# A change to a kernel

A Trainium2 kernel in raw Bass. Each change is traced through the code before it is run; then its result is given, and at the end why.

## The kernel

This version passes the check below. Parts that the changes do not touch are left out, as marked.

~~~python
import concourse.bass as bass
from concourse import mybir
from contextlib import ExitStack
F32 = mybir.dt.float32
F32R = mybir.dt.float32r
ALU = mybir.AluOpType
ACT = mybir.ActivationFunctionType
class Turn:
    def __init__(self, parity, before, prev, now, loaded, stored, layer0=True, layer1=True,
                 final=True, first0=False, first1=False):
        self.parity = parity
        self.now = now
        self.prev = prev
        self.before = before
        self.loaded = loaded
        self.stored = stored
        self.layer0, self.layer1, self.final = layer0, layer1, final
        self.first0 = first0
        self.first1 = first1
def resnorm_kernel(nc, x, adj, w_se, b_se, conv1_w, bn1_g, bn1_b, bn1_m, bn1_v, conv2_w, bn2_g,
                   bn2_b, bn2_m, bn2_v, w_msg, b_msg, w_ih, b_ih, w_hh, b_hh, W, bW, wai, bai,
                   waj, baj, out):
    G, N, D = x.shape
    P = 128
    C = N // P
    TAPS = conv2_w.shape[2]
    PAD = TAPS // 2
    SE = w_se.shape[0]
    AUG = D + 4
    KU = 4 * SE + 4
    VOFF = 32
    EPS = 1e-5
    ALPHA = 0.2
    SINK = -1e9
    MASKED = -9e15 / ALPHA
    ctx = ExitStack()
    with ctx:
        def sb(name, shape, dt=F32):
            return ctx.enter_context(nc.sbuf_tensor(name, shape, dt))
        def sem(name):
            return ctx.enter_context(nc.semaphore(name))
        ctx.enter_context(nc.allow_non_contiguous_dma("parameter vectors as columns, once"))
        ident = sb("ident", [P, P])
        half_power = sb("half_power", [P, C])
        raw_conv1 = sb("raw_conv1", [P, D])
        raw_conv2 = sb("raw_conv2", [P, D * TAPS])
        EVEN, ODD = TAPS // 2 + 1, TAPS // 2
        raw_sums = sb("raw_sums", [P, ODD, D])
        raw_msg = sb("raw_msg", [P, D])
        raw_se = sb("raw_se", [SE, D])
        raw_ih = sb("raw_ih", [P, 3, 2 * D])
        raw_hh = sb("raw_hh", [P, 3, D])
        raw_W = sb("raw_W", [P, D])
        NW = 1 + ODD + TAPS + 9
        wh = sb("wh", [P, NW, D], F32R)
        wl = sb("wl", [P, NW, D], F32R)
        CONV1, CONV_SUM, CONV2 = 0, 1, 1 + ODD
        IH_CONV, IH_MSG, HH = CONV2 + TAPS, CONV2 + TAPS + 3, CONV2 + TAPS + 6
# ... lines 59 to 72 left out
        att_w = sb("att_w", [P, 2])
# ... lines 74 to 76 left out
        adj_in = sb("adj_in", [P, C, N])
        xT = sb("xT", [P, 2, N])
        xh, xl = sb("xh", [P, N], F32R), sb("xl", [P, N], F32R)
        HALF = N // 2
        HW = HALF + PAD
# ... lines 82 to 84 left out
        x_shared = sb("x_shared", [P, N])
        msg_raw = sb("msg_raw", [P, C, AUG])
        msg = sb("msg", [P, C, D])
        s_sq = sb("s_sq", [P, C, SE])
        sq_a, sq_b = sb("sq_a", [P, C, 1]), sb("sq_b", [P, C, 1])
        uv = sb("uv", [P, C, VOFF + KU])
        U, V = sb("U", [KU, N], F32R), sb("V", [KU, N], F32R)
        E = sb("E", [P, 2, N])
        AT = sb("AT", [P, C, N])
        conv_sum = sb("conv_sum", [P, N])
        xc = sb("xc", [P, N])
        xch, xcl = sb("xch", [P, N], F32R), sb("xcl", [P, N], F32R)
# ... lines 97 to 103 left out
        x1 = sb("x1", [P, 2, C, D])
        x1h, x1l = sb("x1h", [P, N], F32R), sb("x1l", [P, N], F32R)
        z = sb("z", [P, C, AUG])
        AJ, AI = D, D + 1
        no_edge = sb("no_edge", [P, C, N])
        ajm = sb("ajm", [P, C, N])
        amax, u_max, leaky_max = sb("amax", [P, C]), sb("u_max", [P, C]), sb("leaky_max", [P, C])
        neg_max, sink_in, sink = sb("neg_max", [P, C]), sb("sink_in", [P, C]), sb("sink", [P, C])
        ai_small = sb("ai_small", [P, C])
        e_small = sb("e_small", [P, C, N])
        e = sb("e", [P, C, N])
        p = sb("p", [P, C, N])
        row_sum, den, rden = sb("row_sum", [P, C]), sb("den", [P, C]), sb("rden", [P, C])
        pT = sb("pT", [P, C, N])
        oT = sb("oT", [P, N])
        y2 = sb("y2", [P, C, D])
        stats2, mv2 = sb("stats2", [P, C, 6]), sb("mv2", [P, C, 2])
        var_eps2, rstd2 = sb("var_eps2", [P, C]), sb("rstd2", [P, C])
        out_sb = sb("out_sb", [P, C, D])
        bank = [ctx.enter_context(nc.psum_tensor(f"bank{k}", [P, N], F32)) for k in range(8)]
        B_CONV = B_R = bank[0]
        B_Z, B_IN, B_HN = bank[1], bank[2], bank[3]
        B_A, B_B = bank[4], bank[5]
        B_C, B_D = bank[6], bank[7]
        def chunk(ap, c, width=P):
            return ap[:, c * width:(c + 1) * width]
        def pair(b):
            return b[:, 0:2 * AUG].rearrange("p (c f) -> p c f", c=2)
        params_loaded, weights_loaded = sem("params_loaded"), sem("weights_loaded")
# ... lines 133 to 137 left out
        x_loaded, adj_loaded, out_free = sem("x_loaded"), sem("adj_loaded"), sem("out_free")
        s = {n: sem(n) for n in (
            "xT_mm xT_done xh_done xl_done conv1_mm h1_done h_diff_done hho_done hlo_done hhd_done hld_done "
            "msg_mm0 msg_mm1 msg_raw0 msg_raw1 msg_done "
            "uv_sh uv_sl uv_squares uv_sum1 uv_sum uv_sqh uv_sql uv_done uv_mm U_done V_done "
            "dist_mm0 dist_mm1 dist_mm2 dist_mm3 adjT_mm0 adjT_mm1 adjT_mm2 adjT_mm3 "
            "E_done0 E_done1 E_done2 E_done3 AT_done0 AT_done1 AT_done2 AT_done3 "
            "no_edge_done shared_mm x_shared_done conv2_mm conv_sum_done xc_done xch_done xcl_done nmp_mm xnh_done xnl_done "
            "hn_mm xgates_mm conv_gates_mm gates_mm ghb_done tr_done tz_done q1_done q2_done "
            "nn_done x_part_done n_part_done y_done "
            "yT_mm stats_done mv_done var_done rstd_done x1_done x1T_mm x1h_done x1l_done "
            "z_mm0 z_mm1 z_done0 z_done1 ajb_mm ai_small_done "
            "ajm_done0 ajm_done1 ajm_done2 ajm_done3 u_max_done leaky_max_done neg_max_done "
            "sink_in_done sink_done e_small0 e_small1 e_small2 e_small3 e_done0 e_done1 e_done2 "
            "e_done3 p_done0 p_done1 p_done2 p_done3 pT_mm0 pT_mm1 pT_mm2 pT_mm3 "
            "pT_done0 pT_done1 pT_done2 pT_done3 att_mm oT_done o_mm den_done rden_done "
            "y2_done stats2_done mv2_done var2_done rstd2_done out_done").split()}
        x_dram = x.rearrange("g (c p) d -> g p c d", p=P)
        adj_dram = adj.rearrange("g (c p) m -> g p c m", p=P)
        out_dram = out.rearrange("g (c p) d -> g p c d", p=P)
        def column(v):
            return v.rearrange("(p a) -> p a", a=1)
        def row_everywhere(v):
            return v.rearrange("(a n) -> a n", a=1).to_broadcast([P, v.shape[0]])
        def run_turns(eng, turn):
            turn(Turn(0, None, None, 1, 16, None, layer1=False, final=False, first0=True))
            turn(Turn(1, None, 1, 2, 32, None, final=False, first1=True))
            regs = {}
            for name in ("gm1", "g0", "g1", "g2", "s0", "s1", "s2", "s3"):
                regs[name] = eng.alloc_register(name)
            with eng.Fori(2, G, 2) as g:
                for k, name in enumerate(("gm1", "g0", "g1", "g2")):
                    eng.reg_add(regs[name], g, k - 1)
                for k in range(4):
                    eng.reg_mul(regs[f"s{k}"], regs[("gm1", "g0", "g1", "g2")[k]], 16)
                v = {name: eng.snap(r, min_val=1) for name, r in regs.items()}
                turn(Turn(0, v["gm1"], v["g0"], v["g1"], v["s2"], v["s0"]))
                turn(Turn(1, v["g0"], v["g1"], v["g2"], v["s3"], v["s1"]))
            turn(Turn(G % 2, G - 1, G, None, None, 16 * (G - 1), layer0=False))
            turn(Turn((G + 1) % 2, G, None, None, None, 16 * G, layer0=False, layer1=False))
        block = ctx.enter_context(nc.Block())
        @block.sync
        def _(sp):
            sp.dma_start(x_in[:], x_dram[0]).then_inc(x_loaded, 16)
            sp.dma_start(raw_conv1[:], conv1_w.rearrange("o i k -> o (i k)")).then_inc(weights_loaded, 16)
            sp.dma_start(raw_conv2[:], conv2_w.rearrange("o i k -> o (i k)")).then_inc(weights_loaded, 16)
            sp.dma_start(raw_msg[:], w_msg).then_inc(weights_loaded, 16)
            sp.dma_start(raw_se[:], w_se).then_inc(weights_loaded, 16)
            sp.dma_start(raw_ih[:], w_ih.rearrange("(a o) i -> o a i", a=3)).then_inc(weights_loaded, 16)
            sp.dma_start(raw_hh[:], w_hh.rearrange("(a o) i -> o a i", a=3)).then_inc(weights_loaded, 16)
            sp.dma_start(raw_W[:], W).then_inc(weights_loaded, 16)
            sp.dma_start(adj_in[:], adj_dram[0]).then_inc(adj_loaded, 16)
            def load_x(g, here):
                sp.wait_ge(s["xT_mm"], here)
                sp.dma_start(x_in[:], x_dram[g]).then_inc(x_loaded, 16)
            def load_adj(g, here):
                sp.wait_ge(s["adjT_mm3"], here)
                sp.wait_ge(s["no_edge_done"], here)
                sp.dma_start(adj_in[:], adj_dram[g]).then_inc(adj_loaded, 16)
            def store(g, here):
                sp.wait_ge(s["out_done"], here)
                sp.dma_start(out_dram[g], out_sb[:]).then_inc(out_free, 16)
            for g in range(2):
                load_x(g + 1, g + 1)
                load_adj(g + 1, g + 1)
            with sp.Fori(2, G - 1) as g:
                load_x(g + 1, g + 1)
                load_adj(g + 1, g + 1)
                store(g - 2, g - 1)
            store(G - 3, G - 2)
            store(G - 2, G - 1)
            store(G - 1, G)
            sp.wait_ge(out_free, 16 * (G + 1))
        @block.gpsimd
        def _(pool):
# ... lines 213 to 222 left out
            pool.wait_ge(constants_ready, 5)
            pool.memset(uv[:, :, 4 * SE + 2:KU], 1.0).then_inc(constants_ready, 1)
            pool.memset(uv[:, :, VOFF + 4 * SE:VOFF + 4 * SE + 2], -1.0).then_inc(constants_ready, 1)
            pool.wait_ge(weights_loaded, 7 * 16)
            taps = raw_conv2[:].rearrange("p (i k) -> p k i", k=TAPS)
            pool.tensor_tensor(raw_sums[:], taps[:, 0:2 * ODD:2, :], taps[:, 1:2 * ODD:2, :],
                               ALU.add).then_inc(taps_summed, 1)
            pool.wait_ge(setup_dve, 1)
            pool.tensor_tensor(bn_scale[:], bn_tmp[:], half_power[:, 0:2], ALU.pow).then_inc(setup_pow, 1)
            def turn(t):
# ... lines 233 to 243 left out
                    def u_view(a):
                        return uv[:, :, 2 * SE * a:2 * SE * (a + 1)].rearrange("p c (b k) -> p c b k", b=2)
                    def v_view(a):
                        return uv[:, :, VOFF:VOFF + 4 * SE].rearrange("p c (b a k) -> p c b a k", b=2, a=2)[:, :, :, a, :]
                    sv = msg_raw[:, :, D:D + SE]
                    def twice(ap):
                        return ap.rearrange("p c (b k) -> p c b k", b=1).to_broadcast([P, C, 2, SE])
# ... lines 251 to 278 left out
                    pool.tensor_scalar(uv[:, :, VOFF + 4 * SE + 2:VOFF + KU],
                                       uv[:, :, 4 * SE:4 * SE + 2], -1.0, None,
                                       ALU.mult).then_inc(s["uv_done"], 1)
                if t.layer1:
                    pool.wait_ge(s["var_done"], t.prev)
                    pool.tensor_tensor(rstd[:], var_eps[:], half_power[:], ALU.pow).then_inc(s["rstd_done"], 1)
                if t.final:
                    pool.wait_ge(s["var2_done"], t.before)
                    pool.tensor_tensor(rstd2[:], var_eps2[:], half_power[:], ALU.pow).then_inc(s["rstd2_done"], 1)
            run_turns(pool, turn)
        @block.scalar
        def _(act):
            for k, v in enumerate((bn1_g, bn1_b, bn1_m, bn1_v, bn2_g, bn2_b, bn2_m, bn2_v)):
# ... lines 292 to 302 left out
            def turn(t):
                par = t.parity
                def exp_dist(c):
                    act.wait_ge(s[f"dist_mm{c}"], t.now)
                    if c >= 2:
                        act.wait_ge(s[f"AT_done{c - 2}"], t.now)
                    elif not t.first0:
                        act.wait_ge(s[f"AT_done{c + 2}"], t.prev)
                    act.activation(E[:, c % 2, :], B_A[:], ACT.Exp).then_inc(s[f"E_done{c}"], 1)
                def p_out(c):
                    act.wait_ge(s[f"pT_mm{c}"], t.before)
                    act.activation(pT[:, :, c * P:(c + 1) * P], B_D[:].rearrange("p (m n) -> p m n", m=C),
                                   ACT.Copy).then_inc(s[f"pT_done{c}"], 1)
                if t.layer1:
                    act.wait_ge(s["hn_mm"], t.prev)
                    act.wait_ge(params_ready, 1)
# ... lines 319 to 331 left out
                if t.layer1:
# ... lines 333 to 336 left out
                    if not t.first1:
                        act.wait_ge(s["n_part_done"], t.before)
                    act.activation(tz[:], B_Z[:], ACT.Tanh, bias=gru_half[:, 1:2], scale=0.5).then_inc(s["tz_done"], 1)
                if t.final:
                    p_out(0)
                if t.layer0:
                    act.wait_ge(s["conv1_mm"], t.now)
                    act.wait_ge(params_ready, 1)
                    if t.first0:
# ... lines 346 to 356 left out
                    act.activation(hh[:, 0, PAD // 2:PAD // 2 + HALF], h1[:, 3:3 + N:2],
                                   ACT.Copy).then_inc(s["hho_done"], 1)
                if t.final:
                    p_out(2)
                if t.layer1:
                    act.wait_ge(s["q2_done"], t.prev)
                    if not t.first1:
                        act.wait_ge(s["n_part_done"], t.before)
                    act.activation(nn[:], q2[:], ACT.Tanh, bias=gru_bi[:, 2:3]).then_inc(s["nn_done"], 1)
                if t.layer0:
                    act.wait_ge(s["h_diff_done"], t.now)
                    if not t.first0:
                        act.wait_ge(s["conv2_mm"], t.prev)
                        act.wait_ge(s["hld_done"], t.prev)
                    act.activation(hh[:, 1:3, :], h_diff[:], ACT.Copy).then_inc(s["hhd_done"], 1)
                if t.layer0:
                    act.wait_ge(s["msg_raw1"], t.now)
                    if not t.first0:
                        act.wait_ge(s["nmp_mm"], t.prev)
                    act.activation(msg[:], msg_raw[:, :, 0:D], ACT.Relu).then_inc(s["msg_done"], 1)
                if t.final:
                    act.wait_ge(s["att_mm"], t.before)
                    act.activation(oT[:], B_D[:], ACT.Copy).then_inc(s["oT_done"], 1)
                if t.layer0:
                    act.wait_ge(s["uv_mm"], t.now)
# ... lines 382 to 384 left out
                if t.layer1:
                    act.wait_ge(s["x1T_mm"], t.prev)
                    if not t.first1:
                        act.wait_ge(s["z_mm1"], t.before)
                    act.activation(x1h[:], B_C[:], ACT.Copy).then_inc(s["x1h_done"], 1)
                if t.layer0:
                    exp_dist(0)
                    exp_dist(1)
                    exp_dist(2)
                    exp_dist(3)
                if t.layer1:
                    for c in range(C):
                        act.wait_ge(s[f"ajm_done{c}"], t.prev)
                        if c == 0:
                            act.wait_ge(s["ai_small_done"], t.prev)
                        if not t.first1:
                            act.wait_ge(s[f"e_done{c}"], t.before)
                        act.activation(e_small[:, c, :], ajm[:, c, :], ACT.Identity, bias=ai_small[:, c:c + 1],
                                       scale=ALPHA).then_inc(s[f"e_small{c}"], 1)
                if t.layer0:
                    act.wait_ge(s["conv_sum_done"], t.now)
                    if not t.first0:
                        act.wait_ge(s["xcl_done"], t.prev)
                    act.activation(xc[:], conv_sum[:], ACT.Relu, bias=bn_shift[:, 1:2]).then_inc(s["xc_done"], 1)
                if t.layer1:
                    act.wait_ge(s["sink_in_done"], t.prev)
                    if not t.first1:
                        act.wait_ge(s["den_done"], t.before)
                    act.activation(sink[:], sink_in[:], ACT.Exp).then_inc(s["sink_done"], 1)
                    for c in range(C):
                        act.wait_ge(s[f"e_done{c}"], t.prev)
                        if not t.first1:
                            act.wait_ge(s[f"pT_mm{c}"], t.before)
                            if c == 0:
                                act.wait_ge(s["den_done"], t.before)
                        act.activation(p[:, c, :], e[:, c, :], ACT.Exp, bias=neg_max[:, c:c + 1],
                                       accum_out=row_sum[:, c:c + 1]).then_inc(s[f"p_done{c}"], 1)
                        if t.layer0 and c == 1:
                            act.wait_ge(s["nmp_mm"], t.now)
                            if not t.first0:
                                act.wait_ge(s["gates_mm"], t.prev)
# ... lines 426 to 432 left out
        def _(dve):
# ... lines 434 to 473 left out
            def by_parity(ap):
                return ap.rearrange("p (i e) -> p e i", e=2)
            def bias_pair(b):
                return b[:].rearrange("p (c f) -> p c f", c=1).to_broadcast([P, 2, AUG])
            def turn(t):
                par = t.parity
                def mask_AT(c):
                    dve.wait_ge(s[f"E_done{c}"], t.now)
                    dve.wait_ge(s[f"adjT_mm{c}"], t.now)
                    if not t.first0:
                        dve.wait_ge(s["nmp_mm"], t.prev)
                    dve.tensor_tensor(AT[:, c, :], E[:, c % 2, :], (B_B, B_IN)[c % 2][:],
                                      ALU.mult).then_inc(s[f"AT_done{c}"], 1)
                def p_out(c):
                    dve.wait_ge(s[f"pT_mm{c}"], t.before)
                    dve.tensor_copy(pT[:, :, c * P:(c + 1) * P],
                                    B_C[:].rearrange("p (m n) -> p m n", m=C)).then_inc(s[f"pT_done{c}"], 1)
                if t.layer0:
                    dve.wait_ge(s["xh_done"], t.now)
                    dve.wait_ge(s["xT_done"], t.now)
# ... lines 494 to 504 left out
                    dve.tensor_tensor(den[:], row_sum[:], sink[:], ALU.add).then_inc(s["den_done"], 1)
# ... lines 506 to 514 left out
                if t.layer1:
                    dve.wait_ge(s["q1_done"], t.prev)
                    if not t.first1:
                        dve.wait_ge(s["nn_done"], t.before)
                    dve.tensor_tensor(q2[:], q1[:], B_IN[:], ALU.add).then_inc(s["q2_done"], 1)
                if t.final:
                    p_out(1)
                if t.layer1:
                    dve.wait_ge(s["tz_done"], t.prev)
                    if not t.first1:
# ... lines 525 to 527 left out
                if t.layer0:
# ... lines 529 to 532 left out
                    dve.tensor_tensor(hl[:, 0, body], h1[:, 3:3 + N:2], hh[:, 0, body].bitcast(F32),
                                      ALU.subtract).then_inc(s["hlo_done"], 1)
                if t.final:
                    p_out(3)
                if t.layer1:
                    dve.wait_ge(s["nn_done"], t.prev)
                    dve.wait_ge(s["tz_done"], t.prev)
# ... lines 540 to 602 left out
                if t.layer1:
                    for k, b in enumerate((B_C, B_D)):
                        dve.wait_ge(s[f"z_mm{k}"], t.prev)
                        if not t.first1:
                            dve.wait_ge(s["att_mm"], t.before)
                            dve.wait_ge(s["e_done3"], t.before)
                            dve.wait_ge(s["u_max_done"], t.before)
                        dve.tensor_tensor(z[:, 2 * k:2 * k + 2, :], pair(b), bias_pair(z_bias),
                                          ALU.add).then_inc(s[f"z_done{k}"], 1)
                    dve.wait_ge(s["z_done1"], t.prev)
                    if not t.first1:
                        dve.wait_ge(s["e_small3"], t.before)
                    dve.tensor_scalar(ai_small[:], z[:, :, AI], ALPHA, None, ALU.mult).then_inc(s["ai_small_done"], 1)
# ... lines 616 to 647 left out
                if t.layer1:
# ... lines 649 to 659 left out
                    if not t.first1:
                        dve.wait_ge(s["sink_done"], t.before)
                    dve.tensor_scalar(sink_in[:], neg_max[:], SINK, None, ALU.add).then_inc(s["sink_in_done"], 1)
                def leaky(c):
                    dve.wait_ge(s[f"e_small{c}"], t.prev)
                    if not t.first1:
                        dve.wait_ge(s[f"p_done{c}"], t.before)
                    dve.scalar_tensor_tensor(out=e[:, c, :], in0=ajm[:, c, :], scalar=z[:, c, AI:AI + 1],
                                             in1=e_small[:, c, :], op0=ALU.add,
                                             op1=ALU.max).then_inc(s[f"e_done{c}"], 1)
                if t.layer1:
                    leaky(0)
# ... lines 672 to 684 left out
                if t.layer0:
                    dve.wait_ge(s["xnh_done"], t.now)
                    if not t.first0:
                        dve.wait_ge(s["gates_mm"], t.prev)
                    dve.tensor_tensor(xnl[:], B_A[:], xnh[:].bitcast(F32), ALU.subtract).then_inc(s["xnl_done"], 1)
                if t.layer0:
                    dve.wait_ge(adj_loaded, t.loaded)
                    if t.layer1:
                        dve.wait_ge(s["ajm_done3"], t.prev)
                    dve.tensor_scalar(no_edge[:], adj_in[:], 0.0, MASKED, ALU.is_le,
                                      ALU.mult).then_inc(s["no_edge_done"], 1)
            def layer_norm_stats(when, src, ready, stats, mv, var_eps, tag, eps):
                dve.wait_ge(s[ready], when)
                for c in range(C):
                    last = dve.bn_stats(stats[:, c, :], src[:, c * P:(c + 1) * P])
                last.then_inc(s[f"stats{tag}_done"], 1)
                dve.wait_ge(constants_ready, 1)
                dve.wait_ge(s[f"stats{tag}_done"], when)
                for c in range(C):
                    last = dve.bn_aggr(mv[:, c, :], stats[:, c, :])
                last.then_inc(s[f"mv{tag}_done"], 1)
                dve.wait_ge(s[f"mv{tag}_done"], when)
                dve.tensor_scalar(var_eps[:], mv[:, :, 1], eps, None, ALU.add).then_inc(s[f"var{tag}_done"], 1)
            run_turns(dve, turn)
        @block.tensor
        def _(pe):
            def three(out, w, r, start, stop):
                pe.matmul(out, w[0], r[0], start=start, stop=False)
                pe.matmul(out, w[0], r[1], start=False, stop=False)
                return pe.matmul(out, w[1], r[0], start=False, stop=stop)
            def weight(k):
                return wh[:, k, :], wl[:, k, :]
            conv2_by_tap = raw_conv2[:].rearrange("p (i k) -> p i k", k=TAPS)
            raws = [raw_conv1[:]] + [raw_sums[:, a, :] for a in range(ODD)] + [conv2_by_tap[:, :, k] for k in range(TAPS)] \
                + [raw_ih[:, a, 0:D] for a in range(3)] + [raw_ih[:, a, D:2 * D] for a in range(3)] \
                + [raw_hh[:, a, :] for a in range(3)]
            pe.wait_ge(constants_ready, 1)
            pe.wait_ge(weights_loaded, 7 * 16)
            pe.wait_ge(params_loaded, 18 * 16)
            pe.transpose(B_C[:, 0:D], raw_msg[:], ident[:])
            pe.transpose(B_C[:, D:D + SE], raw_se[:], ident[0:SE, 0:SE])
            pe.transpose(B_C[:, 256:256 + D], raw_W[:], ident[:])
            pe.matmul(B_C[:, 256 + D:256 + D + 2], raw_W[:], att_w[:], start=True, stop=True)
            pe.matmul(B_D[:, 0:2], bW_col[:].to_broadcast([P, P]), att_w[:], start=True,
                      stop=True).then_inc(att_folded, 1)
            pe.wait_ge(taps_summed, 1)
            for k, raw in enumerate(raws):
# ... lines 732 to 738 left out
            CONVS = 3 * EVEN - 1
            X, XC, XN = (xh, xl), (xch, xcl), (xnh, xnl)
            def full(pr):
                return pr[0][:], pr[1][:]
            def turn(t):
                par = t.parity
                def conv2(first, end):
                    for k in range(first, end):
                        a, part = k % EVEN, k // EVEN
                        if k == EVEN:
                            pe.wait_ge(s["hld_done"], t.now)
                        w = ((CONV_SUM + a if a < ODD else CONV2 + TAPS - 1), CONV2 + 2 * a, CONV2 + 2 * a + 1)[part]
                        last = three((B_Z[:, 0:HALF], B_CONV[:, 0:HALF], B_CONV[:, HALF:N])[part], weight(w),
                                     (hh[:, part, a:a + HALF], hl[:, part, a:a + HALF]),
                                     a == 0, a == (EVEN, EVEN, ODD)[part] - 1)
                        if k == EVEN - 1:
                            last.then_inc(s["shared_mm"], 1)
                    if end == CONVS:
                        last.then_inc(s["conv2_mm"], 1)
# ... lines 758 to 775 left out
                def p_turn(c):
                    b = B_D if c % 2 == 0 else B_C
                    pe.wait_ge(s[f"p_done{c}"], t.before)
                    if c >= 2:
                        pe.wait_ge(s[f"pT_done{c - 2}"], t.before)
                    for m in range(C):
                        last = pe.transpose(chunk(b, m), p[:, c, m * P:(m + 1) * P], ident[:])
                    last.then_inc(s[f"pT_mm{c}"], 1)
                if t.layer0:
                    pe.wait_ge(x_loaded, t.loaded)
# ... lines 786 to 823 left out
                if t.layer1:
                    pe.wait_ge(s["y_done"], t.prev)
                    if t.final:
                        pe.wait_ge(s["pT_done3"], t.before)
                    for c in range(C):
                        last = pe.transpose(chunk(B_C, c), y[:, c * P:(c + 1) * P], ident[:])
                    last.then_inc(s["yT_mm"], 1)
                if t.final:
                    pe.wait_ge(s["pT_done2"], t.before)
                    pe.wait_ge(s["pT_done3"], t.before)
                    for c in range(C):
                        last = pe.matmul(B_D[:], z[:, c, 0:D], pT[:, c, :], start=(c == 0), stop=(c == C - 1))
                    last.then_inc(s["att_mm"], 1)
                if t.layer0:
                    conv2(4, 9)
# ... lines 839 to 878 left out
                if t.layer0:
                    conv2(17, 19)
                    dist_adj(3)
                    conv2(19, CONVS)
                    pe.wait_ge(s["x_shared_done"], t.now)
                    three(B_Z[:], weight(HH + 1), full(X), True, False)
                    pe.wait_ge(s["msg_done"], t.now)
                    pe.wait_ge(s["AT_done3"], t.now)
                    for c in range(C):
                        last = pe.matmul(B_A[:], msg[:, c, :], AT[:, c, :], start=(c == 0), stop=(c == C - 1))
                    last.then_inc(s["nmp_mm"], 1)
                    pe.wait_ge(s["conv_sum_done"], t.now)
                    three(B_R[:], weight(HH), full(X), True, False).then_inc(s["xgates_mm"], 1)
                    pe.wait_ge(s["xcl_done"], t.now)
                    three(B_Z[:], weight(IH_CONV + 1), full(XC), False, False)
# ... lines 894 to 896 left out
_IN = ['x', 'adj', 'L0_gnn_w_se', 'L0_gnn_b_se', 'L0_gnn_conv1_w', 'L0_gnn_bn1_g', 'L0_gnn_bn1_b',
# ... lines 898 to 901 left out
def kernel(**inputs):
# ... lines 903 to 908 left out
    for name in _IN:
        a = _np.ascontiguousarray(inputs[name])
        arrays[f"in_{name}_dram"] = a
        args.append(nc.dram_tensor(f"in_{name}_dram", a.shape, _mybir.dt.from_np(a.dtype),
                                   kind="ExternalInput").ap())
    out = nc.dram_tensor("out_dram", inputs["x"].shape, _mybir.dt.float32, kind="ExternalOutput").ap()
# ... lines 915 to 918 left out
~~~

## The check

Each version is built for the chip and then run in the instruction-level simulator with its race detector on. The run must end, and the outputs must be finite and agree with the reference within bounds. A version can fail by a data race, a semaphore race, a deadlock, NaN or inf, wrong values, a read of memory that it has not written, or a refusal by the build. The simulator fills memory that was never written with NaN and refuses most reads of bytes that still belong to an earlier tile.

## Change 1, to the kernel above

~~~diff
--- before.py
+++ after.py
@@ -42,15 +42,18 @@
         ctx.enter_context(nc.allow_non_contiguous_dma("parameter vectors as columns, once"))
         ident = sb("ident", [P, P])
         half_power = sb("half_power", [P, C])
-        raw_conv1 = sb("raw_conv1", [P, D])
-        raw_conv2 = sb("raw_conv2", [P, D * TAPS])
+        masked = sb("masked", [P, 2, C, N])
+        no_edge, ajm = masked[:, 0, :, :], masked[:, 1, :, :]
+        mask_words = masked[:].rearrange("p a c n -> p (a c n)")
+        scores = sb("scores", [P, C, N])
+        score_words = scores[:].rearrange("p c n -> p (c n)")
         EVEN, ODD = TAPS // 2 + 1, TAPS // 2
-        raw_sums = sb("raw_sums", [P, ODD, D])
-        raw_msg = sb("raw_msg", [P, D])
-        raw_se = sb("raw_se", [SE, D])
-        raw_ih = sb("raw_ih", [P, 3, 2 * D])
-        raw_hh = sb("raw_hh", [P, 3, D])
-        raw_W = sb("raw_W", [P, D])
+        raw_conv2 = mask_words[:, 0:D * TAPS]
+        raw_sums = mask_words[:, D * TAPS:D * (TAPS + ODD)].rearrange("p (a o) -> p a o", a=ODD)
+        raw_conv1, raw_msg, raw_W = (score_words[:, k * D:(k + 1) * D] for k in range(3))
+        raw_se = score_words[0:SE, 3 * D:4 * D]
+        raw_ih = score_words[:, 4 * D:10 * D].rearrange("p (a i) -> p a i", a=3)
+        raw_hh = score_words[:, 10 * D:13 * D].rearrange("p (a i) -> p a i", a=3)
         NW = 1 + ODD + TAPS + 9
         wh = sb("wh", [P, NW, D], F32R)
         wl = sb("wl", [P, NW, D], F32R)
@@ -85,12 +88,14 @@
         x_shared = sb("x_shared", [P, N])
         msg_raw = sb("msg_raw", [P, C, AUG])
         msg = sb("msg", [P, C, D])
+        msgh, msgl = sb("msgh", [P, C, D], F32R), sb("msgl", [P, C, D], F32R)
         s_sq = sb("s_sq", [P, C, SE])
         sq_a, sq_b = sb("sq_a", [P, C, 1]), sb("sq_b", [P, C, 1])
         uv = sb("uv", [P, C, VOFF + KU])
         U, V = sb("U", [KU, N], F32R), sb("V", [KU, N], F32R)
         E = sb("E", [P, 2, N])
-        AT = sb("AT", [P, C, N])
+        AT = sb("AT", [P, 2, N])
+        ATh, ATl = sb("ATh", [P, C, N], F32R), sb("ATl", [P, C, N], F32R)
         conv_sum = sb("conv_sum", [P, N])
         xc = sb("xc", [P, N])
         xch, xcl = sb("xch", [P, N], F32R), sb("xcl", [P, N], F32R)
@@ -104,17 +109,13 @@
         x1 = sb("x1", [P, 2, C, D])
         x1h, x1l = sb("x1h", [P, N], F32R), sb("x1l", [P, N], F32R)
         z = sb("z", [P, C, AUG])
+        zh, zl = sb("zh", [P, C, D], F32R), sb("zl", [P, C, D], F32R)
         AJ, AI = D, D + 1
-        no_edge = sb("no_edge", [P, C, N])
-        ajm = sb("ajm", [P, C, N])
         amax, u_max, leaky_max = sb("amax", [P, C]), sb("u_max", [P, C]), sb("leaky_max", [P, C])
         neg_max, sink_in, sink = sb("neg_max", [P, C]), sb("sink_in", [P, C]), sb("sink", [P, C])
         ai_small = sb("ai_small", [P, C])
-        e_small = sb("e_small", [P, C, N])
-        e = sb("e", [P, C, N])
-        p = sb("p", [P, C, N])
+        pTh, pTl = sb("pTh", [P, C, N], F32R), sb("pTl", [P, C, N], F32R)
         row_sum, den, rden = sb("row_sum", [P, C]), sb("den", [P, C]), sb("rden", [P, C])
-        pT = sb("pT", [P, C, N])
         oT = sb("oT", [P, N])
         y2 = sb("y2", [P, C, D])
         stats2, mv2 = sb("stats2", [P, C, 6]), sb("mv2", [P, C, 2])
@@ -138,19 +139,19 @@
         x_loaded, adj_loaded, out_free = sem("x_loaded"), sem("adj_loaded"), sem("out_free")
         s = {n: sem(n) for n in (
             "xT_mm xT_done xh_done xl_done conv1_mm h1_done h_diff_done hho_done hlo_done hhd_done hld_done "
-            "msg_mm0 msg_mm1 msg_raw0 msg_raw1 msg_done "
+            "msg_mm0 msg_mm1 msg_raw0 msg_raw1 msg_done msgh_done msgl_done "
             "uv_sh uv_sl uv_squares uv_sum1 uv_sum uv_sqh uv_sql uv_done uv_mm U_done V_done "
             "dist_mm0 dist_mm1 dist_mm2 dist_mm3 adjT_mm0 adjT_mm1 adjT_mm2 adjT_mm3 "
-            "E_done0 E_done1 E_done2 E_done3 AT_done0 AT_done1 AT_done2 AT_done3 "
+            "E_done0 E_done1 E_done2 E_done3 AT_done0 AT_done1 AT_done2 AT_done3 ATh_done0 ATh_done1 ATh_done2 ATh_done3 ATl_done0 ATl_done1 ATl_done2 ATl_done3 "
             "no_edge_done shared_mm x_shared_done conv2_mm conv_sum_done xc_done xch_done xcl_done nmp_mm xnh_done xnl_done "
             "hn_mm xgates_mm conv_gates_mm gates_mm ghb_done tr_done tz_done q1_done q2_done "
             "nn_done x_part_done n_part_done y_done "
             "yT_mm stats_done mv_done var_done rstd_done x1_done x1T_mm x1h_done x1l_done "
-            "z_mm0 z_mm1 z_done0 z_done1 ajb_mm ai_small_done "
+            "z_mm0 z_mm1 z_done0 z_done1 zh_done zl_done ajb_mm ai_small_done "
             "ajm_done0 ajm_done1 ajm_done2 ajm_done3 u_max_done leaky_max_done neg_max_done "
             "sink_in_done sink_done e_small0 e_small1 e_small2 e_small3 e_done0 e_done1 e_done2 "
             "e_done3 p_done0 p_done1 p_done2 p_done3 pT_mm0 pT_mm1 pT_mm2 pT_mm3 "
-            "pT_done0 pT_done1 pT_done2 pT_done3 att_mm oT_done o_mm den_done rden_done "
+            "pTh_done0 pTh_done1 pTh_done2 pTh_done3 pTl_done0 pTl_done1 pTl_done2 pTl_done3 att_mm oT_done o_mm den_done rden_done "
             "y2_done stats2_done mv2_done var2_done rstd2_done out_done").split()}
         x_dram = x.rearrange("g (c p) d -> g p c d", p=P)
         adj_dram = adj.rearrange("g (c p) m -> g p c m", p=P)
@@ -179,13 +180,13 @@
         @block.sync
         def _(sp):
             sp.dma_start(x_in[:], x_dram[0]).then_inc(x_loaded, 16)
-            sp.dma_start(raw_conv1[:], conv1_w.rearrange("o i k -> o (i k)")).then_inc(weights_loaded, 16)
-            sp.dma_start(raw_conv2[:], conv2_w.rearrange("o i k -> o (i k)")).then_inc(weights_loaded, 16)
-            sp.dma_start(raw_msg[:], w_msg).then_inc(weights_loaded, 16)
-            sp.dma_start(raw_se[:], w_se).then_inc(weights_loaded, 16)
-            sp.dma_start(raw_ih[:], w_ih.rearrange("(a o) i -> o a i", a=3)).then_inc(weights_loaded, 16)
-            sp.dma_start(raw_hh[:], w_hh.rearrange("(a o) i -> o a i", a=3)).then_inc(weights_loaded, 16)
-            sp.dma_start(raw_W[:], W).then_inc(weights_loaded, 16)
+            sp.dma_start(raw_conv1, conv1_w.rearrange("o i k -> o (i k)")).then_inc(weights_loaded, 16)
+            sp.dma_start(raw_conv2, conv2_w.rearrange("o i k -> o (i k)")).then_inc(weights_loaded, 16)
+            sp.dma_start(raw_msg, w_msg).then_inc(weights_loaded, 16)
+            sp.dma_start(raw_se, w_se).then_inc(weights_loaded, 16)
+            sp.dma_start(raw_ih, w_ih.rearrange("(a o) i -> o a i", a=3)).then_inc(weights_loaded, 16)
+            sp.dma_start(raw_hh, w_hh.rearrange("(a o) i -> o a i", a=3)).then_inc(weights_loaded, 16)
+            sp.dma_start(raw_W, W).then_inc(weights_loaded, 16)
             sp.dma_start(adj_in[:], adj_dram[0]).then_inc(adj_loaded, 16)
             def load_x(g, here):
                 sp.wait_ge(s["xT_mm"], here)
@@ -224,8 +225,8 @@
             pool.memset(uv[:, :, 4 * SE + 2:KU], 1.0).then_inc(constants_ready, 1)
             pool.memset(uv[:, :, VOFF + 4 * SE:VOFF + 4 * SE + 2], -1.0).then_inc(constants_ready, 1)
             pool.wait_ge(weights_loaded, 7 * 16)
-            taps = raw_conv2[:].rearrange("p (i k) -> p k i", k=TAPS)
-            pool.tensor_tensor(raw_sums[:], taps[:, 0:2 * ODD:2, :], taps[:, 1:2 * ODD:2, :],
+            taps = raw_conv2.rearrange("p (i k) -> p k i", k=TAPS)
+            pool.tensor_tensor(raw_sums, taps[:, 0:2 * ODD:2, :], taps[:, 1:2 * ODD:2, :],
                                ALU.add).then_inc(taps_summed, 1)
             pool.wait_ge(setup_dve, 1)
             pool.tensor_tensor(bn_scale[:], bn_tmp[:], half_power[:, 0:2], ALU.pow).then_inc(setup_pow, 1)
@@ -279,12 +280,34 @@
                     pool.tensor_scalar(uv[:, :, VOFF + 4 * SE + 2:VOFF + KU],
                                        uv[:, :, 4 * SE:4 * SE + 2], -1.0, None,
                                        ALU.mult).then_inc(s["uv_done"], 1)
+                def AT_low(c):
+                    pool.wait_ge(s[f"ATh_done{c}"], t.now)
+                    if not t.first0:
+                        pool.wait_ge(s["nmp_mm"], t.prev)
+                    pool.tensor_tensor(ATl[:, c, :], AT[:, c % 2, :], ATh[:, c, :].bitcast(F32),
+                                       ALU.subtract).then_inc(s[f"ATl_done{c}"], 1)
                 if t.layer1:
                     pool.wait_ge(s["var_done"], t.prev)
                     pool.tensor_tensor(rstd[:], var_eps[:], half_power[:], ALU.pow).then_inc(s["rstd_done"], 1)
+                if t.layer0:
+                    pool.wait_ge(s["msgh_done"], t.now)
+                    if not t.first0:
+                        pool.wait_ge(s["nmp_mm"], t.prev)
+                    pool.tensor_tensor(msgl[:], msg[:], msgh[:].bitcast(F32), ALU.subtract).then_inc(s["msgl_done"], 1)
+                    AT_low(0)
                 if t.final:
                     pool.wait_ge(s["var2_done"], t.before)
                     pool.tensor_tensor(rstd2[:], var_eps2[:], half_power[:], ALU.pow).then_inc(s["rstd2_done"], 1)
+                if t.layer0:
+                    AT_low(1)
+                if t.layer1:
+                    pool.wait_ge(s["zh_done"], t.prev)
+                    if not t.first1:
+                        pool.wait_ge(s["att_mm"], t.before)
+                    pool.tensor_tensor(zl[:], z[:, :, 0:D], zh[:].bitcast(F32), ALU.subtract).then_inc(s["zl_done"], 1)
+                if t.layer0:
+                    AT_low(2)
+                    AT_low(3)
             run_turns(pool, turn)
         @block.scalar
         def _(act):
@@ -311,8 +334,14 @@
                     act.activation(E[:, c % 2, :], B_A[:], ACT.Exp).then_inc(s[f"E_done{c}"], 1)
                 def p_out(c):
                     act.wait_ge(s[f"pT_mm{c}"], t.before)
-                    act.activation(pT[:, :, c * P:(c + 1) * P], B_D[:].rearrange("p (m n) -> p m n", m=C),
-                                   ACT.Copy).then_inc(s[f"pT_done{c}"], 1)
+                    act.activation(pTh[:, :, c * P:(c + 1) * P],
+                                   (B_D, B_C)[c % 2][:].rearrange("p (m n) -> p m n", m=C),
+                                   ACT.Copy).then_inc(s[f"pTh_done{c}"], 1)
+                def AT_high(c):
+                    act.wait_ge(s[f"AT_done{c}"], t.now)
+                    if not t.first0:
+                        act.wait_ge(s["nmp_mm"], t.prev)
+                    act.activation(ATh[:, c, :], AT[:, c % 2, :], ACT.Copy).then_inc(s[f"ATh_done{c}"], 1)
                 if t.layer1:
                     act.wait_ge(s["hn_mm"], t.prev)
                     act.wait_ge(params_ready, 1)
@@ -339,6 +368,7 @@
                     act.activation(tz[:], B_Z[:], ACT.Tanh, bias=gru_half[:, 1:2], scale=0.5).then_inc(s["tz_done"], 1)
                 if t.final:
                     p_out(0)
+                    p_out(1)
                 if t.layer0:
                     act.wait_ge(s["conv1_mm"], t.now)
                     act.wait_ge(params_ready, 1)
@@ -358,6 +388,7 @@
                                    ACT.Copy).then_inc(s["hho_done"], 1)
                 if t.final:
                     p_out(2)
+                    p_out(3)
                 if t.layer1:
                     act.wait_ge(s["q2_done"], t.prev)
                     if not t.first1:
@@ -372,8 +403,12 @@
                 if t.layer0:
                     act.wait_ge(s["msg_raw1"], t.now)
                     if not t.first0:
+                        act.wait_ge(s["msgl_done"], t.prev)
+                    act.activation(msg[:], msg_raw[:, :, 0:D], ACT.Relu).then_inc(s["msg_done"], 1)
+                    act.wait_ge(s["msg_done"], t.now)
+                    if not t.first0:
                         act.wait_ge(s["nmp_mm"], t.prev)
-                    act.activation(msg[:], msg_raw[:, :, 0:D], ACT.Relu).then_inc(s["msg_done"], 1)
+                    act.activation(msgh[:], msg[:], ACT.Copy).then_inc(s["msgh_done"], 1)
                 if t.final:
                     act.wait_ge(s["att_mm"], t.before)
                     act.activation(oT[:], B_D[:], ACT.Copy).then_inc(s["oT_done"], 1)
@@ -390,18 +425,29 @@
                 if t.layer0:
                     exp_dist(0)
                     exp_dist(1)
+                    AT_high(0)
                     exp_dist(2)
+                    AT_high(1)
+                if t.layer1:
+                    act.wait_ge(s["z_done1"], t.prev)
+                    if not t.first1:
+                        act.wait_ge(s["att_mm"], t.before)
+                        act.wait_ge(s["zl_done"], t.before)
+                    act.activation(zh[:], z[:, :, 0:D], ACT.Copy).then_inc(s["zh_done"], 1)
+                if t.layer0:
                     exp_dist(3)
+                    AT_high(2)
                 if t.layer1:
                     for c in range(C):
                         act.wait_ge(s[f"ajm_done{c}"], t.prev)
                         if c == 0:
                             act.wait_ge(s["ai_small_done"], t.prev)
                         if not t.first1:
-                            act.wait_ge(s[f"e_done{c}"], t.before)
-                        act.activation(e_small[:, c, :], ajm[:, c, :], ACT.Identity, bias=ai_small[:, c:c + 1],
+                            act.wait_ge(s[f"pT_mm{c}"], t.before)
+                        act.activation(scores[:, c, :], ajm[:, c, :], ACT.Identity, bias=ai_small[:, c:c + 1],
                                        scale=ALPHA).then_inc(s[f"e_small{c}"], 1)
                 if t.layer0:
+                    AT_high(3)
                     act.wait_ge(s["conv_sum_done"], t.now)
                     if not t.first0:
                         act.wait_ge(s["xcl_done"], t.prev)
@@ -414,10 +460,8 @@
                     for c in range(C):
                         act.wait_ge(s[f"e_done{c}"], t.prev)
                         if not t.first1:
-                            act.wait_ge(s[f"pT_mm{c}"], t.before)
-                            if c == 0:
-                                act.wait_ge(s["den_done"], t.before)
-                        act.activation(p[:, c, :], e[:, c, :], ACT.Exp, bias=neg_max[:, c:c + 1],
+                            act.wait_ge(s["den_done"], t.before)
+                        act.activation(scores[:, c, :], scores[:, c, :], ACT.Exp, bias=neg_max[:, c:c + 1],
                                        accum_out=row_sum[:, c:c + 1]).then_inc(s[f"p_done{c}"], 1)
                         if t.layer0 and c == 1:
                             act.wait_ge(s["nmp_mm"], t.now)
@@ -480,14 +524,21 @@
                 def mask_AT(c):
                     dve.wait_ge(s[f"E_done{c}"], t.now)
                     dve.wait_ge(s[f"adjT_mm{c}"], t.now)
-                    if not t.first0:
-                        dve.wait_ge(s["nmp_mm"], t.prev)
-                    dve.tensor_tensor(AT[:, c, :], E[:, c % 2, :], (B_B, B_IN)[c % 2][:],
+                    if c >= 2:
+                        dve.wait_ge(s[f"ATh_done{c - 2}"], t.now)
+                        dve.wait_ge(s[f"ATl_done{c - 2}"], t.now)
+                    elif not t.first0:
+                        dve.wait_ge(s[f"ATh_done{c + 2}"], t.prev)
+                        dve.wait_ge(s[f"ATl_done{c + 2}"], t.prev)
+                    dve.tensor_tensor(AT[:, c % 2, :], E[:, c % 2, :], (B_B, B_IN)[c % 2][:],
                                       ALU.mult).then_inc(s[f"AT_done{c}"], 1)
                 def p_out(c):
                     dve.wait_ge(s[f"pT_mm{c}"], t.before)
-                    dve.tensor_copy(pT[:, :, c * P:(c + 1) * P],
-                                    B_C[:].rearrange("p (m n) -> p m n", m=C)).then_inc(s[f"pT_done{c}"], 1)
+                    dve.wait_ge(s[f"pTh_done{c}"], t.before)
+                    here = pTh[:, :, c * P:(c + 1) * P]
+                    dve.tensor_tensor(pTl[:, :, c * P:(c + 1) * P],
+                                      (B_D, B_C)[c % 2][:].rearrange("p (m n) -> p m n", m=C), here.bitcast(F32),
+                                      ALU.subtract).then_inc(s[f"pTl_done{c}"], 1)
                 if t.layer0:
                     dve.wait_ge(s["xh_done"], t.now)
                     dve.wait_ge(s["xT_done"], t.now)
@@ -518,6 +569,7 @@
                         dve.wait_ge(s["nn_done"], t.before)
                     dve.tensor_tensor(q2[:], q1[:], B_IN[:], ALU.add).then_inc(s["q2_done"], 1)
                 if t.final:
+                    p_out(0)
                     p_out(1)
                 if t.layer1:
                     dve.wait_ge(s["tz_done"], t.prev)
@@ -533,6 +585,7 @@
                     dve.tensor_tensor(hl[:, 0, body], h1[:, 3:3 + N:2], hh[:, 0, body].bitcast(F32),
                                       ALU.subtract).then_inc(s["hlo_done"], 1)
                 if t.final:
+                    p_out(2)
                     p_out(3)
                 if t.layer1:
                     dve.wait_ge(s["nn_done"], t.prev)
@@ -604,7 +657,8 @@
                     for k, b in enumerate((B_C, B_D)):
                         dve.wait_ge(s[f"z_mm{k}"], t.prev)
                         if not t.first1:
-                            dve.wait_ge(s["att_mm"], t.before)
+                            dve.wait_ge(s["zl_done"], t.before)
+                            dve.wait_ge(s["zh_done"], t.before)
                             dve.wait_ge(s["e_done3"], t.before)
                             dve.wait_ge(s["u_max_done"], t.before)
                         dve.tensor_tensor(z[:, 2 * k:2 * k + 2, :], pair(b), bias_pair(z_bias),
@@ -662,10 +716,8 @@
                     dve.tensor_scalar(sink_in[:], neg_max[:], SINK, None, ALU.add).then_inc(s["sink_in_done"], 1)
                 def leaky(c):
                     dve.wait_ge(s[f"e_small{c}"], t.prev)
-                    if not t.first1:
-                        dve.wait_ge(s[f"p_done{c}"], t.before)
-                    dve.scalar_tensor_tensor(out=e[:, c, :], in0=ajm[:, c, :], scalar=z[:, c, AI:AI + 1],
-                                             in1=e_small[:, c, :], op0=ALU.add,
+                    dve.scalar_tensor_tensor(out=scores[:, c, :], in0=ajm[:, c, :], scalar=z[:, c, AI:AI + 1],
+                                             in1=scores[:, c, :], op0=ALU.add,
                                              op1=ALU.max).then_inc(s[f"e_done{c}"], 1)
                 if t.layer1:
                     leaky(0)
@@ -691,7 +743,7 @@
                     dve.wait_ge(adj_loaded, t.loaded)
                     if t.layer1:
                         dve.wait_ge(s["ajm_done3"], t.prev)
-                    dve.tensor_scalar(no_edge[:], adj_in[:], 0.0, MASKED, ALU.is_le,
+                    dve.tensor_scalar(no_edge, adj_in[:], 0.0, MASKED, ALU.is_le,
                                       ALU.mult).then_inc(s["no_edge_done"], 1)
             def layer_norm_stats(when, src, ready, stats, mv, var_eps, tag, eps):
                 dve.wait_ge(s[ready], when)
@@ -714,17 +766,17 @@
                 return pe.matmul(out, w[1], r[0], start=False, stop=stop)
             def weight(k):
                 return wh[:, k, :], wl[:, k, :]
-            conv2_by_tap = raw_conv2[:].rearrange("p (i k) -> p i k", k=TAPS)
-            raws = [raw_conv1[:]] + [raw_sums[:, a, :] for a in range(ODD)] + [conv2_by_tap[:, :, k] for k in range(TAPS)] \
+            conv2_by_tap = raw_conv2.rearrange("p (i k) -> p i k", k=TAPS)
+            raws = [raw_conv1] + [raw_sums[:, a, :] for a in range(ODD)] + [conv2_by_tap[:, :, k] for k in range(TAPS)] \
                 + [raw_ih[:, a, 0:D] for a in range(3)] + [raw_ih[:, a, D:2 * D] for a in range(3)] \
                 + [raw_hh[:, a, :] for a in range(3)]
             pe.wait_ge(constants_ready, 1)
             pe.wait_ge(weights_loaded, 7 * 16)
             pe.wait_ge(params_loaded, 18 * 16)
-            pe.transpose(B_C[:, 0:D], raw_msg[:], ident[:])
-            pe.transpose(B_C[:, D:D + SE], raw_se[:], ident[0:SE, 0:SE])
-            pe.transpose(B_C[:, 256:256 + D], raw_W[:], ident[:])
-            pe.matmul(B_C[:, 256 + D:256 + D + 2], raw_W[:], att_w[:], start=True, stop=True)
+            pe.transpose(B_C[:, 0:D], raw_msg, ident[:])
+            pe.transpose(B_C[:, D:D + SE], raw_se, ident[0:SE, 0:SE])
+            pe.transpose(B_C[:, 256:256 + D], raw_W, ident[:])
+            pe.matmul(B_C[:, 256 + D:256 + D + 2], raw_W, att_w[:], start=True, stop=True)
             pe.matmul(B_D[:, 0:2], bW_col[:].to_broadcast([P, P]), att_w[:], start=True,
                       stop=True).then_inc(att_folded, 1)
             pe.wait_ge(taps_summed, 1)
@@ -777,9 +829,9 @@
                     b = B_D if c % 2 == 0 else B_C
                     pe.wait_ge(s[f"p_done{c}"], t.before)
                     if c >= 2:
-                        pe.wait_ge(s[f"pT_done{c - 2}"], t.before)
+                        pe.wait_ge(s[f"pTl_done{c - 2}"], t.before)
                     for m in range(C):
-                        last = pe.transpose(chunk(b, m), p[:, c, m * P:(m + 1) * P], ident[:])
+                        last = pe.transpose(chunk(b, m), scores[:, c, m * P:(m + 1) * P], ident[:])
                     last.then_inc(s[f"pT_mm{c}"], 1)
                 if t.layer0:
                     pe.wait_ge(x_loaded, t.loaded)
@@ -824,15 +876,17 @@
                 if t.layer1:
                     pe.wait_ge(s["y_done"], t.prev)
                     if t.final:
-                        pe.wait_ge(s["pT_done3"], t.before)
+                        pe.wait_ge(s["pTl_done3"], t.before)
                     for c in range(C):
                         last = pe.transpose(chunk(B_C, c), y[:, c * P:(c + 1) * P], ident[:])
                     last.then_inc(s["yT_mm"], 1)
                 if t.final:
-                    pe.wait_ge(s["pT_done2"], t.before)
-                    pe.wait_ge(s["pT_done3"], t.before)
-                    for c in range(C):
-                        last = pe.matmul(B_D[:], z[:, c, 0:D], pT[:, c, :], start=(c == 0), stop=(c == C - 1))
+                    pe.wait_ge(s["pTl_done2"], t.before)
+                    pe.wait_ge(s["pTl_done3"], t.before)
+                    pe.wait_ge(s["zl_done"], t.before)
+                    for c in range(C):
+                        last = three(B_D[:], (zh[:, c, :], zl[:, c, :]), (pTh[:, c, :], pTl[:, c, :]),
+                                     c == 0, c == C - 1)
                     last.then_inc(s["att_mm"], 1)
                 if t.layer0:
                     conv2(4, 9)
@@ -882,10 +936,13 @@
                     conv2(19, CONVS)
                     pe.wait_ge(s["x_shared_done"], t.now)
                     three(B_Z[:], weight(HH + 1), full(X), True, False)
-                    pe.wait_ge(s["msg_done"], t.now)
-                    pe.wait_ge(s["AT_done3"], t.now)
-                    for c in range(C):
-                        last = pe.matmul(B_A[:], msg[:, c, :], AT[:, c, :], start=(c == 0), stop=(c == C - 1))
+                    pe.wait_ge(s["E_done3"], t.now)
+                    pe.wait_ge(s["msgl_done"], t.now)
+                    for c in range(C):
+                        pe.wait_ge(s[f"ATh_done{c}"], t.now)
+                        pe.wait_ge(s[f"ATl_done{c}"], t.now)
+                        last = three(B_A[:], (msgh[:, c, :], msgl[:, c, :]), (ATh[:, c, :], ATl[:, c, :]),
+                                     c == 0, c == C - 1)
                     last.then_inc(s["nmp_mm"], 1)
                     pe.wait_ge(s["conv_sum_done"], t.now)
                     three(B_R[:], weight(HH), full(X), True, False).then_inc(s["xgates_mm"], 1)
~~~

### Trace

1. Hunks in order.
 - `masked` [P,2,C,N] now backs `no_edge`, `ajm`, `raw_conv2` and `raw_sums`. `scores` [P,C,N] backs the other raw weights and replaces `e_small`, `e` and `p`.
 - New F32R pairs are `msgh/msgl`, `ATh/ATl`, `zh/zl` and `pTh/pTl`. `AT` shrinks to two slots, and `pT` goes.
 - Semaphores: `pT_done*` becomes `pTh_done*` and `pTl_done*`. `msgh`, `msgl`, `ATh`, `ATl`, `zh` and `zl` are added.
 - Weight DMAs and the taps sum use the views.
 - Pool gains `msgl`, `AT_low` and `zl`.
 - ACT gains `p_out(1)`, `p_out(3)`, `AT_high`, `msgh` and `zh`, and scores are updated in place.
 - DVE changes `mask_AT`, `p_out`, the z waits and `leaky`.
 - PE changes the `p_turn`, `yT`, attention and `nmp` waits, and uses `three` for the two products.

2. Space and views. A bank of [P,N] F32 gives N = 512 and C = 4, with D = 128. `TAPS` is not printed; 17 fits `CONVS = 3*EVEN - 1 = 26`. `masked` holds 4096 words, and the raw views need 2176 + 1024 = 3200. `scores` holds 2048 and the views end at 13*128 = 1664. Removed buffers come to about 19200 words and added ones to 17408, so SBUF use falls. Listed semaphores go from 123 to 139, plus 17 others; the core has 256, of which some are reserved.

3. Can the first turn overwrite raw weights still being read? `no_edge` is written by DVE at the end of turn 0, after waits such as `adjT_mm{c}` and `xnh_done`. Those increments come from, or follow, PE work issued after every setup transpose, and the Trainium skill's TensorE page says matmuls complete in program order. The Pool read of `raw_conv2` finishes before `pe.wait_ge(taps_summed, 1)`. `ajm` and `scores` are first written in turn 1. The aliasing is ordered.

4. In-place scores. For graph g: ACT writes `scores[:, c, :]`; DVE waits `e_small{c}` and rewrites it; ACT waits `e_done{c}` and applies Exp; PE waits `p_done{c}` and transposes one turn later. The next write waits `pT_mm{c}` at `t.before`. Turn 1 skips that through `first1`; the loop's first turn (g=2) has before = 1, and turn 1 incremented `p_done` once. `row_sum` is guarded by `den_done`. Each in-place operand uses the same access pattern for input and output, and the two-tensor DVE form has no 2-port mode. The removed `e_done` and `p_done` waits guarded buffers that no longer exist.

5. AT slots. Mask 0 writes slot 0; `AT_high(0)` waits `AT_done0`; `AT_low(0)` waits `ATh_done0`, which carries `AT_done0` through ACT. Mask 2 reuses slot 0 after `ATh_done0` and `ATl_done0`; mask 0 of the next turn waits both for c=2 at `t.prev`. `ATh` and `ATl` rewrites wait `nmp_mm` at `t.prev`. Removal of the `AT_done3` wait on PE would expose B_A to exp 3, but `pe.wait_ge(s["E_done3"], t.now)` covers that bank.

6. msg and z. `msg` is rewritten after `msgl_done` of the previous graph, which implies `msgh_done`. `msgh` and `msgl` wait `nmp_mm`. `z` no longer waits `att_mm`; attention now reads only `zh/zl`, whose writers each wait `att_mm` at `t.before`, and the z write waits both splits. Did DVE rely on that `att_mm` wait for its `pTl` write? No: `pTl` waits `pT_mm{c}` of this turn, issued on PE after the previous `att_mm`.

7. PSUM during `p_out`. ACT reads B_D or B_C after `pT_mm{c}`; DVE reads the same bank only after `pTh_done{c}`, so the readers never share it. PE rewrites after `pTl_done{c-2}`; `yT_mm` waits `pTl_done3`, and attention waits `pTl_done2` and `pTl_done3`. No collision appears.

8. Operands. Pool's new inputs are all SBUF (`AT`, `msg`, `z` and their high parts). ACT and DVE read PSUM with SBUF outputs, and each DVE instruction has one PSUM tensor. The matmuls have F32R on both sides, and `three` passes start only on the first product of c=0 and stop on the last of c=3. High parts come from converting writes, low parts from subtraction, so precision holds.

9. Deadlock through ACT's `p_out(1)` ahead of h1? It needs `pT_mm1`. DVE formerly took that output before `hlo`, so PE cannot place `p_turn(1)` behind conv2, which needs `hl`. `p_out(3)` before `nn` is similar: DVE already took it before waiting `nn_done`. `p_turn(2)` now depends on DVE's q2, fed by the previous graph's gates; its PE position is left out, though `p_turn(3)` already depended on a point after q2.

10. Deadlock through `AT_high(3)` behind the e_small loop? It needs `ajm_done3`, hence `ajb_mm`. In the passing code `xc` also sat behind that loop and PE waits `xcl_done` soon after `nmp`. The printed lines between hold no ajb product, so `ajb_mm` is issued before `nmp`. The chain to `nmp_mm` therefore moves.

11. Pool order is rstd, msgl, AT_low(0), rstd2, AT_low(1), zl, AT_low(2), AT_low(3). Mask 2 needs `ATl_done0`, hence `var_done`; ACT's x1h already precedes exp 0, so the variance is earlier. Mask 3 needs `ATl_done1`, behind `var2_done`, and `E_done3`, behind `zh_done` and `z_done1`. DVE's positions for mask 3 and the second statistics are left out (lines 540 to 602 and 616 to 647). `dist_adj(3)` on PE comes very late, just before `nmp`, which agrees with a mask 3 issued after z, but its body is also left out. No printed line closes a cycle.

12. Tail turns: `Turn(G%2, G-1, G, ...)` runs zh and zl for G with `att_mm` at G-1; the last turn takes attention for G with `zl_done` at G. Counts match.

13. Weighing. No printed fault remains. The riskiest new access is the rewrite of an `AT` slot read by two engines, closed by `dve.wait_ge(s[f"ATl_done{c - 2}"], t.now)` and its `ATh_done` partner. The remaining danger is a wait cycle in the left-out DVE order. The forecast is a pass.

Verdict before the run: it passes the check (chance of passing: 80 in 100).

### Result

The version passed the check.

## Why change 1 passed

A near version failed with a data race:

~~~text
PsumBankConflict: PSUM bank conflict (core 0): PE WRITE(bank4) and the earlier Activation READ(bank4) both use PSUM bank 4, partitions 0-31, and nothing orders them: the earlier instruction is Activation instruction #32 and engine PE is only synchronized with Activation instructions through #30.
Prior Instruction I-409 : ACT Activation wait:S[AT_done1]>=1 out=[dt.float32@E_set+512:[[1024, 128], [1, 512]]] in=[dt.float32@bank4_set:[[512, 128], [1, 512]], 0, 1, 0] func=ActivationFunctionType.Exp  update:S[E_done3]++1
[cut]
~~~

From that version to this one:

~~~diff
--- before.py
+++ after.py
@@ -937,4 +937,5 @@
                     pe.wait_ge(s["x_shared_done"], t.now)
                     three(B_Z[:], weight(HH + 1), full(X), True, False)
+                    pe.wait_ge(s["E_done3"], t.now)
                     pe.wait_ge(s["msgl_done"], t.now)
                     for c in range(C):
~~~

The easiest place to break was the node-message product into `B_A`, which is `bank4`. The removed `AT_done3` wait also told PE that the last exponential had finished reading that bank, because the mask reads E after `E_done3`. The new loop waits only for `ATh_done0` and `ATl_done0` before its first product, the one with `start` true. In ACT's order `exp_dist(3)` comes after `AT_high(0)` and `AT_high(1)`, so those waits say nothing about it.

The line that keeps it right is `pe.wait_ge(s["E_done3"], t.now)`, ahead of the loop.

The near version differs only by that line. Its message names the earlier ACT read of `bank4`: I-409, waiting `AT_done1`, writing E at offset 512 and updating `E_done3`, which is `exp_dist(3)`. PE was synchronized with ACT only through #30, and the read is #32. The message does not print the PE instruction; it is likely the first product of `three(B_A[:], ...)`. The waits come from the code. The rule that two engines must be ordered on one bank and quadrant comes from the message and from the Trainium skill's PSUM page.

On a chip. No chip run of this version is shown, and a pass in the simulator leaves that open.

The trace in hindsight. The forecast was right. Step 5 decided it: it names the removed `AT_done3` wait, the exposed B_A, and `E_done3` as cover. Step 13 then ranks the `AT` slot as riskiest, while the near version's fault lay at B_A. Step 2 is false: "Listed semaphores go from 123 to 139"; the list holds 122 names, and 16 added make 138. Step 2's 17 for `TAPS` is a guess, since neither it nor 26 is printed. Steps 9 and 11 leave PE and DVE placement to left-out lines; the pass settles their wait-cycle doubts for the simulator.

To carry over. When a PE wait on a consumer's semaphore is replaced by finer waits per chunk, check whether the old wait also covered another engine's last read of the PSUM bank that the first product overwrites.
